# A change to a kernel

A Trainium2 kernel in raw Bass. Each change is traced through the code before it is run; then its result is given, and at the end why.

## The inputs

From the reference program:

~~~python
kernel_name = 'mk_metaformer_d1_conv_nhwc256_r2_0e5ce5'
~~~

The reference program's inputs, by name, type and shape:

~~~text
x: float32 [1, 192, 192, 128]
L0_conv_l_pair: float32 [1, 192, 192, 128]
L0_conv_protein_pair: float32 [1, 192, 192, 128]
L0_conv_inter_pair: float32 [1, 192, 192, 128]
L0_conv_z_mask: float32 [1, 192, 192]
L0_conv_ln_g: float32 [128]
L0_conv_ln_b: float32 [128]
L0_conv_lnc_g: float32 [64]
L0_conv_lnc_b: float32 [64]
L0_conv_Wg1: float32 [128, 64]
L0_conv_bg1: float32 [64]
L0_conv_Wg2: float32 [128, 64]
L0_conv_bg2: float32 [64]
L0_conv_Wg3: float32 [128, 64]
L0_conv_bg3: float32 [64]
L0_conv_W1: float32 [128, 64]
L0_conv_b1: float32 [64]
L0_conv_W2: float32 [128, 64]
L0_conv_b2: float32 [64]
L0_conv_W3: float32 [128, 64]
L0_conv_b3: float32 [64]
L0_conv_Wend: float32 [128, 128]
L0_conv_bend: float32 [128]
L0_conv_Wsum: float32 [64, 128]
L0_conv_bsum: float32 [128]
L0_ffn_Wr: float32 [128, 8]
L0_ffn_br: float32 [8]
L0_ffn_W1: float32 [8, 128, 256]
L0_ffn_b1: float32 [8, 256]
L0_ffn_W2: float32 [8, 256, 128]
L0_ffn_b2: float32 [8, 128]
L0_ffn_gamma: float32 [128]
L0_ffn_beta: float32 [128]
~~~

## The kernel

This version passes the check below. Parts that the changes do not touch are left out, as marked.

~~~python
from contextlib import ExitStack
import concourse.bass as bass
from concourse import mybir
F32 = mybir.dt.float32
F32R = mybir.dt.float32r
I32 = mybir.dt.int32
ALU = mybir.AluOpType
ACT = mybir.ActivationFunctionType
AX = mybir.AxisListType
P = 128
N = 192
CH = 128
# ... lines 13 to 17 left out
HIGH = HALF_A
TPB = LOW + HIGH
NB_HIGH = N - P
CC = 8
NCG = HID // CC
TOKENS = N * N
EXPERTS = 8
FF = 256
NCHUNK = 2 * FF // P
CAPACITY = -(-TOKENS * 5 // (4 * EXPERTS))
EPS5 = 1e-5
# ... lines 29 to 39 stand in the diff
    def link(self, ins):
        self.count += 1
        ins.then_inc(self.sem, 1)
        self.eng.wait_ge(self.sem, self.count)
def load_tiles(eng, dst, src, n, sem, tiles=(0, TPB)):
    lo, hi = tiles
    for t in range(lo, min(hi, LOW), HALF_A):
        eng.dma_start(dst[:, t:t + HALF_A, :],
                      src[bass.ds(BLOCK_A * n + t, HALF_A), 0:P, :].rearrange("a b c -> b a c")).then_inc(sem, 16)
    if hi > LOW:
        for h in range(2):
            eng.dma_start(dst[64 * h:64 * h + 64, LOW:TPB, :],
                          src[bass.ds(BLOCK_A * n + HALF_A * h, HALF_A), P:N, :].rearrange("a b c -> b a c")
                          ).then_inc(sem, 16)
# ... lines 54 to 56 left out
LN_STEPS = 17
def ln_step(nc, dve, step, stepped, before, stats, work, channels, mulv, addv, rstd, shift, plus=0.0):
    v = nc.vector
    mean2, m2, diff, sq, var, t = (work[:, k, :] for k in range(6))
    y = rstd
    if step > 0:
        dve.wait_ge(stepped, before + step)
    if step == 0:
        ins = v.tensor_tensor(work[:, 0:2, :].rearrange("p k w -> p w k"), stats[:, :, 1:3], stats[:, :, 4:6], ALU.add)
    elif step == 1:
        ins = v.tensor_tensor(diff, stats[:, :, 1], stats[:, :, 4], ALU.subtract)
    elif step == 2:
        ins = v.scalar_tensor_tensor(sq, diff, 0.25 * mulv, diff, ALU.mult, ALU.mult)
    elif step == 3:
        ins = v.scalar_tensor_tensor(var, m2, mulv / channels, sq, ALU.mult, ALU.add)
    elif step == 4:
        ins = v.tensor_scalar(var, var, addv, None, ALU.add)
    elif step == 5:
        ins = v.tensor_scalar(t.bitcast(I32), var.bitcast(I32), 1, None, ALU.arith_shift_right)
    elif step == 6:
        ins = v.tensor_scalar(y.bitcast(I32), t.bitcast(I32), -1.0, float(RSQRT_MAGIC), ALU.mult, ALU.add)
    elif step < 16:
        if step % 3 == 1:
            ins = v.tensor_tensor(t, y, y, ALU.mult)
        elif step % 3 == 2:
            ins = v.scalar_tensor_tensor(t, t, -0.5, var, ALU.mult, ALU.mult)
        else:
            ins = v.scalar_tensor_tensor(y, t, 1.5, y, ALU.add, ALU.mult)
    else:
        ins = v.scalar_tensor_tensor(shift, mean2, -0.5, y, ALU.mult, ALU.mult)
    ins.then_inc(stepped, 1)
KINDS_C = 2
TRI_KIND, X2_KIND = 0, 1
def ln_pair_step(nc, dve, step, stepped, before, stats, work, channels, coefs):
    v = nc.vector
    kinds = [k for k in range(KINDS_C) if channels[k]]
    lo, hi = kinds[0], kinds[-1] + 1
    part = lambda ap: ap[:, lo:hi, :].rearrange("p k w -> p (k w)")
    mean2, m2, diff, sq, var, t = (part(work[:, q]) for q in range(6))
    y, shift = part(coefs[:, 0]), part(coefs[:, 1])
    of = stats[:, lo:hi].rearrange("p k w s -> p (k w) s")
    if step > 0:
        dve.wait_ge(stepped, before + step)
    if step == 0:
        ins = v.tensor_tensor(work[:, 0:2, lo:hi, :].rearrange("p q k w -> p (k w) q"), of[:, :, 1:3], of[:, :, 4:6], ALU.add)
    elif step == 1:
        ins = v.tensor_tensor(diff, of[:, :, 1], of[:, :, 4], ALU.subtract)
    elif step == 2:
        ins = v.scalar_tensor_tensor(sq, diff, 0.25, diff, ALU.mult, ALU.mult)
    elif step == 3:
        for k in kinds:
            ins = v.scalar_tensor_tensor(work[:, 4, k, :], work[:, 1, k, :], 1.0 / channels[k], work[:, 3, k, :], ALU.mult, ALU.add)
    elif step == 4:
        ins = v.tensor_scalar(var, var, EPS5, None, ALU.add)
    elif step == 5:
        ins = v.tensor_scalar(t.bitcast(I32), var.bitcast(I32), 1, None, ALU.arith_shift_right)
    elif step == 6:
        ins = v.tensor_scalar(y.bitcast(I32), t.bitcast(I32), -1.0, float(RSQRT_MAGIC), ALU.mult, ALU.add)
    elif step < 16:
        if step % 3 == 1:
            ins = v.tensor_tensor(t, y, y, ALU.mult)
        elif step % 3 == 2:
            ins = v.scalar_tensor_tensor(t, t, -0.5, var, ALU.mult, ALU.mult)
        else:
            ins = v.scalar_tensor_tensor(y, t, 1.5, y, ALU.add, ALU.mult)
    else:
        ins = v.scalar_tensor_tensor(shift, mean2, -0.5, y, ALU.mult, ALU.mult)
    ins.then_inc(stepped, 1)
def setup_parts(nc, d, s, ctx, ps):
    sb = lambda name, shape, dt=F32: ctx.enter_context(nc.sbuf_tensor(name, shape, dt))
    sem = lambda name: ctx.enter_context(nc.semaphore(name))
# ... lines 128 to 137 left out
    loaded, ident_made, const_made = sem("setup_loaded"), sem("ident_made"), sem("const_made")
    folds_made, folded, zm_turned, own = sem("folds_made"), sem("folded"), sem("zm_turned"), sem("setup_own")
# ... lines 140 to 154 left out
    def sync(sp):
        for dst, src in loads[0::2]:
            sp.dma_start(dst, src).then_inc(loaded, 16)
    def scalar(act):
        for dst, src in loads[1::2]:
            act.dma_start(dst, src).then_inc(loaded, 16)
# ... lines 161 to 170 left out
    def vector_first(dve):
        dve.wait_ge(const_made, 3)
        dve.wait_ge(loaded, 16 * n_loads)
        dve.wait_ge(more_loaded, 16 * len(more_loads))
        chain = Chain(dve, own)
        v = nc.vector
        chain.link(v.tensor_tensor(ln_b[:], ln_b[:], ln_g[:], ALU.subtract))
        chain.link(v.tensor_tensor(lnc_b[:], lnc_b[:], lnc_g[:], ALU.subtract))
        v.tensor_scalar(fold[:], zeros[:], ln_b[:, 0:1], 1.0 / CH, ALU.add, ALU.mult).then_inc(folds_made, 1)
        v.tensor_scalar(foldc[:], zeros[0:HID, :], lnc_b[0:HID, 0:1], 1.0 / HID, ALU.add, ALU.mult).then_inc(folds_made, 1)
        chain.link(v.tensor_scalar(bias_row[:, 0:512], bias_row[:, 0:512], 1.0 / CH, None, ALU.mult))
        v.tensor_scalar(bias_row[:, 512:640], bias_row[:, 512:640], 1.0 / HID, None, ALU.mult).then_inc(folds_made, 1)
    def vector(dve):
        v = nc.vector
        dve.wait_ge(folded, 1)
        v.scalar_tensor_tensor(s["w_all"][:], w_raw[:], ln_g[:, 0:1], ps[:, 0, :], ALU.mult, ALU.add)
        dve.wait_ge(folded, 2)
        for h in range(2):
            half = slice(HID * h, HID * h + HID)
            v.scalar_tensor_tensor(s["ws2"][half, CH * h:CH * h + CH], ws_raw[half, :], lnc_g[half, 0:1],
                                   ps[half, 1, 0:CH], ALU.mult, ALU.add)
# ... lines 192 to 198 left out
    def tensor(pe):
        pe.wait_ge(ident_made, 2)
        pe.wait_ge(loaded, 16 * n_loads)
# ... lines 202 to 210 left out
        nc.tensor.matmul(ps[:, 1, 0:CH], foldc[:], ws_raw[0:HID, :], start=True, stop=False)
        nc.tensor.matmul(ps[:, 1, 0:CH], s["ones"][0:1, :], bias_row[:, 512:640], start=False, stop=True).then_inc(folded, 1)
    return sync, scalar, gpsimd, vector_first, vector, tensor, mask_made
PASSES = (("x", 3, 2), ("pp", 1, 4), ("lp", 1, 4), ("ip", 1, 4))
GROUPS_A = []
for _s, (_name, _k, _size) in enumerate(PASSES):
# ... lines 217 to 222 stand in the diff
def share_out(table, first, per, i, ahead, items):
    for k, item in enumerate(items):
# ... lines 225 to 240 stand in the diff
OPERAND_SIZES = [OPERAND + SPARE * (name == "ab1_high") for name in OPERANDS]
OPERAND_AT = {name: sum(OPERAND_SIZES[:k]) + OPERAND_SIZES[k] - OPERAND for k, name in enumerate(OPERANDS)}
def operand_views(flat):
    return {name: flat[:, sum(OPERAND_SIZES[:k]):sum(OPERAND_SIZES[:k + 1])] for k, name in enumerate(OPERANDS)}
def operand_loads(bufs, d, name, g, a_lo, a_hi):
    lo, hi = CC * a_lo, CC * a_hi
    view = lambda name, rows, g: d[name][rows, bass.ds(g, 1), lo:hi].rearrange("b o c -> b (o c)")
    to = lambda rows=slice(0, P), shift=0: bufs[name][rows, lo + shift:hi + shift]
# ... lines 249 to 255 left out
    return [(to(), view({"ab1_low": "s_ab", "pp_low": "s_pp", "ab2_low": "s_ab", "lp_low": "s_lp"}[name], low,
                        g + NCG * (name == "ab2_low")))]
N_LOADS = 9
def project_phase(nc, d, s):
    with ExitStack() as ctx:
        sb = lambda name, shape, dt=F32: ctx.enter_context(nc.sbuf_tensor(name, shape, dt))
# ... lines 262 to 271 stand in the diff
        ip_prod = sb("ip_prod", [P, 4, 4 * HID])
        low_out = [sb("low_ab", [P, 2 * NCG, LOW * CC]), sb("low_pp", [P, NCG, LOW * CC]), sb("low_lp", [P, NCG, LOW * CC])]
# ... lines 274 to 281 stand in the diff
        gated, masked, multiplied = sem("gated"), sem("masked"), sem("multiplied")
        stored = [sem("stored_ab"), sem("stored_pp"), sem("stored_lp")]
        setup = setup_parts(nc, d, s, ctx, psZ[:].rearrange("p a b c -> p (a b) c"))
        setup_sync, setup_scalar, setup_gpsimd, setup_vector_first, setup_vector, setup_tensor, mask_made = setup
        block = ctx.enter_context(nc.Block())
        srcs = [d[name] for name, _, _ in PASSES]
        def ahead(G, step, last):
            if G + step < NG_A:
                return G + step, GROUPS_A[G + step]
            return None if last else (G + step, GROUPS_A[G + step - NG_A])
        def act_share(i, t0):
            return 2 if (i == 1 and t0 < 12) or (i == 3 and t0 == TPB - 4) else 1
        def act_tiles(i, t0, size):
            return list(range(t0, t0 + act_share(i, t0)))
        def pool_tiles(i, t0, size):
            return list(range(t0 + act_share(i, t0), t0 + size))
        def all_blocks(body):
            for n in range(NBLK):
                body(n, n == NBLK - 1)
        @block.sync
        def _(sp):
            def load_operands(names, a_lo, a_hi):
# ... lines 304 to 318 stand in the diff
                        load_operands(OPERANDS[2 * i:2 * i + 2], 0, N - BLOCK_A)
                    if i < 3:
                        sp.wait_ge(multiplied, NG_A * n + PASS_END[i])
                        dst = (d["s_ab"], d["s_pp"], d["s_lp"])[i]
                        sp.dma_start(dst[0:P, :, bass.ds(CC * BLOCK_A * n, CC * BLOCK_A)],
                                     low_out[i][:]).then_inc(stored[i], 16)
                        for h in range(2):
                            sp.dma_start(dst[P:N, :, bass.ds(CC * BLOCK_A * n + CC * HALF_A * h, CC * HALF_A)],
                                         high_out[i][64 * h:64 * h + 64]
                                         ).then_inc(stored[i], 16)
            for n in range(NBLK):
                body(n, n == NBLK - 1)
# ... lines 331 to 342 stand in the diff
        @block.scalar
        def _(act):
            def op(x, r, b):
                return nc.scalar.activation(x, x, ACT.Identity, bias=b, scale=r)
            def copy_turned(n, count, grp):
                i, g, t0, size = grp
                act.wait_ge(turned, NG_A * n + count + 1)
                need(act, projected, NG_A * n + count - 1)
                nc.scalar.copy(xT[:, count % 2, 0:size * P], psT[:, count % 2, 0:size * P]).then_inc(copied, 1)
            def body(n, last):
                for G, (i, g, t0, size) in enumerate(GROUPS_A):
                    norm(act.wait_ge, op, normed_act, n, G, act_tiles, last)
                    nxt = ahead(G, 1, last)
                    if nxt:
                        copy_turned(n, *nxt)
                    k = PASSES[i][1]
                    act.wait_ge(projected, NG_A * n + G + 1)
# ... lines 360 to 363 left out
                    need(act, multiplied, NG_A * n + G - 1)
# ... lines 365 to 369 left out
            copy_turned(0, 0, GROUPS_A[0])
            all_blocks(body)
        @block.gpsimd
        def _(pool):
            def op(x, r, b):
                return nc.gpsimd.tensor_scalar(x, x, r, b, ALU.mult, ALU.add)
            def wait(sem, value):
                wait_by_event(pool, sem, value, pool_passed)
            def times_ab3(n, g):
                pool.wait_ge(multiplied, NG_A * n + AT_IP + g + 1)
                tiles = slice(4 * g, 4 * g + 4)
                nc.gpsimd.tensor_tensor(s["tri"][:, TPB * n + 4 * g:TPB * n + 4 * g + 4, :],
                                        ip_prod[:, g % 4, :].rearrange("p (t c) -> p t c", t=4),
                                        ab3[:, tiles, :], ALU.mult).then_inc(q_made, 1)
            def body(n, last):
                for G, (i, g, t0, size) in enumerate(GROUPS_A):
                    norm(wait, op, normed_pool, n, G, pool_tiles, last)
                    if i == 0:
                        pool.wait_ge(gated, NG_A * n + G + 1)
                        gates = sig[:, G % 2, 0:size * 3 * HID].rearrange("p (t c) -> p t c", t=size)
                        zm = s["mask"][:, bass.ds(TPB * n + t0, size)].unsqueeze(2).broadcast_to([P, size, 3 * HID])
# ... lines 391 to 396 left out
            for G in (-3, -2, -1):
                norm(wait, op, normed_pool, 0, G, pool_tiles, False)
# ... lines 399 to 403 left out
        def _(pe):
# ... lines 405 to 408 left out
            def turn(n, count, grp):
                i, g, t0, size = grp
                pe.wait_ge(normed_act, NG_A * n + count + 1)
                pe.wait_ge(normed_pool, NG_A * n + count + 1)
                need(pe, copied, NG_A * n + count - 1)
                for j in range(size):
                    ins = nc.tensor.transpose(psT[:, count % 2, j * P:j * P + P], tiles_in[i][:, t0 + j, :], s["ident"][:])
                ins.then_inc(turned, 1)
            def body(n, last):
                for G, (i, g, t0, size) in enumerate(GROUPS_A):
                    nxt = ahead(G, 1, last)
                    if nxt:
                        turn(n, *nxt)
                    pe.wait_ge(copied, NG_A * n + G + 1)
                    need(pe, multiplied, NG_A * n + G - 2)
                    for j in range(size):
                        out = psZ[:, G % 3, j, 0:6 * HID] if i == 0 else psZ[:, G % 3, 0, j * P:j * P + P]
                        ins = nc.tensor.matmul(out, xT[:, G % 2, j * P:j * P + P], rhs[i], start=True, stop=True)
                    ins.then_inc(projected, 1)
            turn(0, 0, GROUPS_A[0])
            pe.wait_ge(mask_made, 1)
            all_blocks(body)
# ... lines 431 to 469 stand in the diff
                        dve.wait_ge(gated, NG_A * n + G + 1)
                    if g == 0 and i < 3:
                        need(dve, stored[i], 48 * n)
                    if i == 0 and g % 2 == 0:
                        need(dve, q_made, QG * (n - 1) + g // 2 + 1)
                    if i == 3:
                        need(dve, q_made, QG * n + g - 3)
                    def operand_out(first, by_channel):
                        buf, a, t = (low_out[i], LOW, t0) if t0 < LOW else (high_out[i], HIGH, t0 - LOW)
                        part = buf[:, first:first + NCG]
                        if by_channel:
                            return part.rearrange("p g (c a) -> p g c a", a=a)[:, :, :, t:t + size].rearrange("p g c a -> p a g c")
                        return part.rearrange("p g (a c) -> p g a c", a=a)[:, :, t:t + size, :].rearrange("p g a c -> p a g c")
# ... lines 483 to 492 left out
                    else:
                        z = psZ[:, G % 3, 0, :].rearrange("p (t c) -> p t c", t=size)[:, :, 0:HID]
                        gate = gate[:, 0:size * HID].rearrange("p (t c) -> p t c", t=size)
                        if i < 3:
                            v.tensor_tensor(operand_out(0, i == 1), z.rearrange("p t (g c) -> p t g c", c=CC),
                                            gate.rearrange("p t (g c) -> p t g c", c=CC), ALU.mult).then_inc(multiplied, 1)
# ... lines 499 to 510 stand in the diff
    X, H = 2 * TPB * CH, 8 * CH
    return (shared[:, 0:X].rearrange("p (r t c) -> p r t c", r=2, t=TPB),
            shared[:, X:X + H].rearrange("p (r t c) -> p r t c", r=4, t=2))
def ffn_inputs(s):
    shared = s["shared"]
# ... lines 516 to 518 left out
def triangle_phase(nc, d, s):
    with ExitStack() as ctx:
        sb = lambda name, shape, dt=F32: ctx.enter_context(nc.sbuf_tensor(name, shape, dt))
        sem = lambda name: ctx.enter_context(nc.semaphore(name))
        flats = [s["shared"], sb("operands_odd", [P, sum(OPERAND_SIZES)])]
# ... lines 524 to 533 left out
        loaded = s["operands_loaded"]
        turned, copied, summed, taken = sem("turned_b"), sem("copied_b"), sem("summed_b"), sem("taken_b")
# ... lines 536 to 542 left out
        def _(sp):
            def body(m, last):
                for par in range(2):
                    g = 2 * m + par
                    later = not isinstance(m, int) or m > 0
                    need(sp, summed, CC * (g - 1) if later else 0)
                    if not isinstance(m, int) or g > 0:
                        for name in OPERANDS:
                            for dst, src in operand_loads(sets[par], d, name, g, 0, N):
                                sp.dma_start(dst, src).then_inc(loaded[par], 16)
            loops(sp, body)
            sp.wait_ge(summed, CC * (NCG - 1))
            for p in range(2):
                for k, ch in enumerate(CHUNKS):
                    load_tiles(sp, mix_buffers(s)[0][:, p], d["x"], p, s["loaded_x"][p][k], ch)
        @block.tensor
        def _(pe):
            ident = s["ident"]
            def turn(m, par, q):
                Q = PAIR * par + q
                if q == 0:
                    pe.wait_ge(loaded[par], 16 * N_LOADS * (m + 2 - par))
                need(pe, copied, 2 * PAIR * m + Q - 1)
# ... lines 566 to 571 left out
                ins.then_inc(turned, 1)
            def body(m, last):
                for Q in range(2 * PAIR):
                    par, q = divmod(Q, PAIR)
                    for e in range(2):
# ... lines 577 to 579 left out
                        need(pe, taken, 2 * (2 * CC * m + C - 3))
                        out, turned_ab1 = psO[:, C % 4, :], ab1T[:, Q % 2, e, :]
                        steps = ((turned_ab1[:, 0:P], turned_ab1[:, P:N], pp_low[par][:, :, c, :]),
                                 (lp_low[par][:, 0:P, c], lp_low[par][:, P:N, c], ab2_low[par][:, :, c, :]),
                                 (sta_high[par][:, 0:P, c], sta_high[par][:, P:N, c], mov_high[par][:, :, c, :]))
                        for k, (sta, _, mov) in enumerate(steps):
                            nc.tensor.matmul(out[:, 0:N], sta, mov, start=(k == 0), stop=(k == 2))
                        for k, (_, sta, mov) in enumerate(steps):
                            for h in range(2):
                                part = mov[:, :, HIGH * h:HIGH * h + HIGH] if k < 2 else mov.rearrange("p (n h) a -> p n h a", h=2)[:, :, h, :]
                                ins = nc.tensor.matmul(out[64 * h:64 * h + 64, N:N + N // 2], sta, part,
# ... lines 591 to 594 left out
                        elif e == 0 and not last:
# ... lines 596 to 599 left out
        def _(act):
            def body(m, last):
                for Q in range(2 * PAIR):
                    par, q = divmod(Q, PAIR)
                    act.wait_ge(turned, 2 * PAIR * m + Q + 1)
                    need(act, summed, 2 * (2 * PAIR * m + Q - 1))
# ... lines 606 to 610 left out
        def _(dve):
            tri = s["tri"][:].rearrange("p (n u) c -> p n u c", u=TPB)
            def add(tiles, part):
                nc.vector.tensor_tensor(tiles, part, tiles, ALU.add).then_inc(taken, 1)
            def body(m, last):
                for C in range(2 * CC):
                    dve.wait_ge(summed, 2 * CC * m + C + 1)
                    src = psO[:, C % 4, :]
                    at = bass.ds(2 * CC * m + C, 1)
                    add(tri[:, :, 0:LOW, at].rearrange("p n u o -> p n (u o)"), src[:, 0:N].rearrange("p (n u) -> p n u", u=LOW))
                    add(tri[:, :, LOW:TPB, at].rearrange("p n u o -> p n (u o)"),
                        src[:, N:N + N // 2].rearrange("p (n u) -> p n u", u=HIGH))
# ... lines 623 to 629 stand in the diff
        sem = lambda name: ctx.enter_context(nc.semaphore(name))
        x_in, xh = mix_buffers(s)
        x2 = sb("x2_c", [P, 2, TPB, CH])
        coef_x = sb("coef_x_now", [P, 2, 2, TPB])
        coefs = sb("coefs_c", [P, 2, 2, KINDS_C, TPB])
        coef_t, coef_2 = coefs[:, :, :, TRI_KIND, :], coefs[:, :, :, X2_KIND, :]
        tri_n = sb("tri_n", [P, 4, 2, HID])
        xT, gate, y = sb("xT_c", [P, 2, 3 * P]), sb("end_gate", [P, 2, 2, CH]), sb("y_c", [P, 2, 2, CH])
        stats = sb("stats_c", [P, 2, KINDS_C, TPB, 6])
        stats_t, stats_x = stats[:, :, TRI_KIND], stats[:, :, X2_KIND]
        work = sb("work_c", [P, 6, KINDS_C, TPB])
# ... lines 641 to 643 left out
        chunk_sems = lambda name: [sem(f"{name}_{k}") for k in range(len(CHUNKS))]
# ... lines 645 to 647 left out
        tri_normed_pool, turned, copied, projected, gated, tri_projected = (
            sem(k) for k in ("tri_normed_pool", "turned_c", "copied_c", "projected_c", "gated_c", "tri_projected"))
        tri_normed_act = sem("tri_normed_act")
        statted_t, statted_x, pool_passed = sem("statted_t"), sem("statted_x"), sem("pool_passed_c")
        stepped, shifted_t, coefst_ready, coefs2_ready = (
# ... lines 653 to 679 left out
        def _(sp):
            def slot(m, par, j):
                n = 2 * m + par
                for k, (lo, hi) in enumerate(CHUNKS):
                    if j == hi // 2 - 1:
                        sp.wait_ge(x2_made, PAIRS * n + hi // 2)
                        sp.dma_start(d["s_x2"][bass.ds(n, 1), :, lo * CH:hi * CH].rearrange("o p c -> (o p) c"),
                                     x2[:, par, lo:hi, :].rearrange("p t c -> p (t c)")).then_inc(stored[par][k], 16)
                        if there(m + 1, par):
                            load_tiles(sp, x_in[:, par], d["x"], n + 2, loaded_x[par][k], (lo, hi))
            all_pairs(slot)
            for par in range(2):
                for k in range(len(CHUNKS)):
                    sp.wait_ge(stored[par][k], 16 * NBLK // 2)
        def norm_x(wait, op, sem_out, m, par, j, which):
            n, t = 2 * m + par, 2 * j + which
            k = CHUNK_OF[t]
            if j == 0:
                wait(coefx_ready, n + 1)
            if 2 * j == CHUNKS[k][0]:
                wait(loaded_x[par][k], 16 * CHUNK_DMAS[k] * (m + 1))
            if not isinstance(m, int) or PAIRS * n + j > 3:
                wait(turned, PAIRS * n + j - 3)
            op(xh[:, j % 4, which, :], x_in[:, par, t, :], coef_x[:, par, 0, t:t + 1], coef_x[:, par, 1, t:t + 1]
               ).then_inc(sem_out, 1)
        def norm_tri(wait, op, sem_out, m, par, j, which):
            n, t = 2 * m + par, 2 * j + which
            if j == 0:
                wait(coefst_ready, n + 1)
            if not isinstance(m, int) or PAIRS * n + j > 3:
                wait(turned, PAIRS * n + j - 3)
            op(tri_n[:, j % 4, which, :], s["tri"][:, bass.ds(TPB * n + t, 1), :].rearrange("p o c -> p (o c)"),
               coef_t[:, par, 0, t:t + 1], coef_t[:, par, 1, t:t + 1]).then_inc(sem_out, 1)
        @block.scalar
        def _(act):
            def op(out, x, r, b):
                return nc.scalar.activation(out, x, ACT.Identity, bias=b, scale=r)
            def copy_turned(m, par, j):
                c = PAIRS * (2 * m + par) + j
                act.wait_ge(turned, c + 1)
                need(act, tri_projected, c - 1)
                nc.scalar.copy(xT[:, j % 2, :], psT[:, j % 2, 0:3 * P]).then_inc(copied, 1)
            def slot(m, par, j):
# ... lines 723 to 730 left out
                need(act, y_made, c - 1)
# ... lines 732 to 739 left out
        def _(pool):
            def op(out, x, r, b):
                return nc.gpsimd.tensor_scalar(out, x, r, b, ALU.mult, ALU.add)
            def wait(sem, value):
                wait_by_event(pool, sem, value, pool_passed)
            def slot(m, par, j):
                n = 2 * m + par
                three = after(m, par, j, 3)
                if three:
                    norm_x(wait, op, normed_pool, *three, 1)
                    norm_tri(wait, op, tri_normed_pool, *three, 1)
# ... lines 751 to 756 left out
                nc.gpsimd.tensor_tensor(x2[:, par, 2 * j:2 * j + 2, :], y[:, j % 2], x_in[:, par, 2 * j:2 * j + 2, :],
                                        ALU.add).then_inc(x2_made, 1)
            for j in range(3):
                norm_x(wait, op, normed_pool, 0, 0, j, 1)
                norm_tri(wait, op, tri_normed_pool, 0, 0, j, 1)
            all_pairs(slot)
        @block.tensor
        def _(pe):
            w_end = s["w_all"][:, 6 * HID:6 * HID + CH]
            def turn(m, par, j):
# ... lines 767 to 774 left out
                nc.tensor.transpose(psT[:, j % 2, 2 * P:3 * P], tri_n[:, j % 4].rearrange("p t c -> p (t c)"), s["ident"][:]
                                    ).then_inc(turned, 1)
# ... lines 777 to 810 left out
        def _(dve):
            v = nc.vector
            chain_steps = LN_STEPS + 2
            def coef_x_of(m, par):
                n = 2 * m + par
                v.tensor_copy(coef_x[:, par], s["coef_x"][:, :, bass.ds(TPB * n, TPB)]).then_inc(coefx_ready, 1)
# ... lines 817 to 822 left out
            def coef_step(m, par, step):
                n = 2 * m + par
                before = LN_STEPS * n
                tri_there, x2_there = there(m, par), there(m - 1, par)
                now = coefs[:, par]
                if step < LN_STEPS:
                    if step == 0:
                        if tri_there:
                            dve.wait_ge(statted_t, n + 1)
                        if x2_there:
                            dve.wait_ge(statted_x, n - 1)
                            need(dve, routed, PAIRS * (n - 3) + 2)
                    ln_pair_step(nc, dve, step, stepped, before, stats[:, par], work, (HID if tri_there else 0, CH if x2_there else 0), now)
                elif step == LN_STEPS:
                    dve.wait_ge(stepped, before + LN_STEPS)
                    if tri_there:
                        v.tensor_scalar(now[:, 1, TRI_KIND, :], now[:, 1, TRI_KIND, :], 1.0, None, ALU.add).then_inc(shifted_t, 1)
                    if x2_there:
                        v.tensor_copy(s["coef_2"][:, :, bass.ds(TPB * (n - 2), TPB)], coef_2[:, par]).then_inc(coefs2_ready, 1)
                elif tri_there:
                    dve.wait_ge(shifted_t, n + 1)
                    zm = s["mask"][:, bass.ds(TPB * n, TPB)].unsqueeze(1).broadcast_to([P, 2, TPB])
                    v.tensor_tensor(coef_t[:, par], coef_t[:, par], zm, ALU.mult).then_inc(coefst_ready, 1)
# ... lines 846 to 882 left out
def load_x2(eng, d, s, n, k):
    lo, hi = CHUNKS[k]
    eng.dma_start(s["x2"][:, lo:hi, :].rearrange("p t c -> p (t c)"),
                  d["s_x2"][bass.ds(n, 1), :, lo * CH:hi * CH].rearrange("o p c -> (o p) c")).then_inc(s["x2_loaded"][k], 16)
# ... lines 887 to 889 left out
    ins = nc.vector.tensor_scalar(s["xh_d"][:, g % 2, i, :], s["x2"][:, t, :], r, b, ALU.mult, ALU.add)
    if i == 3:
        ins.then_inc(s["normed_d"], 1)
def route_phase(nc, d, s):
    with ExitStack() as ctx:
        sb = lambda name, shape, dt=F32: ctx.enter_context(nc.sbuf_tensor(name, shape, dt))
        sem = lambda name: ctx.enter_context(nc.semaphore(name))
        E = EXPERTS
# ... lines 898 to 902 left out
        sq = sb("router_squares", [1, 3, E, E])
# ... lines 904 to 911 left out
        loaded, below_made, own, own_a = sem("route_loaded"), sem("below_made"), sem("dve_own_r"), sem("act_exp")
        summed_shift, mean_made, turned, mean_kept, logits = (
# ... lines 914 to 922 left out
        def _(pool):
# ... lines 924 to 928 left out
        def _(sp):
            sp.dma_start(wr[:], d["Wr"]).then_inc(loaded, 16)
            sp.dma_start(br[:], d["br"].rearrange("(o e) -> o e", o=1)).then_inc(loaded, 16)
# ... lines 932 to 947 left out
        def _(pe):
# ... lines 949 to 952 left out
            nc.tensor.matmul(ps[:, 0, 0:1], mean[:], ones[:, 0:1], start=False, stop=True).then_inc(turned, 1)
            pe.wait_ge(mean_kept, 1)
            pe.wait_ge(loaded, 32)
# ... lines 956 to 964 left out
        def _(act):
# ... lines 966 to 972 left out
        def _(dve):
# ... lines 974 to 979 left out
            dve.wait_ge(turned, 1)
# ... lines 981 to 1010 left out
            v.tensor_tensor(scal[:, 5:6], val[:, 1:2], val[:, 0:1], ALU.subtract).then_inc(gap_made, 1)
# ... lines 1012 to 1023 left out
            v.scalar_tensor_tensor(b2_row[:], b2_raw[:, 0, :], w_col[0:1, 0:1], b2_raw[:, 1, :], ALU.mult, ALU.add).then_inc(b2_made, 1)
# ... lines 1025 to 1035 left out
def ffn_phase(nc, d, s):
    with ExitStack() as ctx:
        sb = lambda name, shape, dt=F32: ctx.enter_context(nc.sbuf_tensor(name, shape, dt))
        sem = lambda name: ctx.enter_context(nc.semaphore(name))
# ... lines 1040 to 1045 left out
        stats, work, coef = sb("stats_d", [P, TPB, 6]), sb("work_d", [P, 6, TPB]), sb("coef_d", [P, 2, 2, TPB])
# ... lines 1047 to 1049 left out
        loaded, stored = s["x2_loaded"], [sem(f"stored_out_{i}") for i in range(len(CHUNKS))]
        normed = s["normed_d"]
        turned, copied, raised, gelued, lowered = (sem(f"{k}_d") for k in ("turned", "copied", "raised", "gelued", "lowered"))
# ... lines 1053 to 1055 left out
        statted, stepped = sem("statted_d"), sem("coef_stepped_d")
# ... lines 1057 to 1080 left out
        def _(sp):
            def store(m, par, k):
                n = 2 * m + par
                lo, hi = CHUNKS[k]
                sp.wait_ge(final, NG * n + hi // 4)
                if hi <= LOW:
                    sp.dma_start(d["out"][bass.ds(BLOCK_A * n + lo, hi - lo), 0:P, :].rearrange("a b c -> b a c"),
                                 o_buf[:, lo:hi, :]).then_inc(stored[k], 16)
                else:
                    for h in range(2):
                        sp.dma_start(d["out"][bass.ds(BLOCK_A * n + HALF_A * h, HALF_A), P:N, :].rearrange("a b c -> b a c"),
                                     o_buf[64 * h:64 * h + 64, lo:hi, :]).then_inc(stored[k], 16)
# ... lines 1093 to 1102 left out
            for k in range(len(CHUNKS)):
                sp.wait_ge(stored[k], 16 * CHUNK_DMAS[k] * NBLK)
# ... lines 1105 to 1110 left out
        def _(act):
            def op(out, x, r, b):
                return nc.scalar.activation(out, x, ACT.Identity, bias=b, scale=r)
            def copy_turned(m, par, g):
                act.wait_ge(turned, at(m, par, g) + 1)
                need(act, raised, NCHUNK * (at(m, par, g) - 1))
                nc.scalar.copy(xT_high[:, g % 2, :], psT[:, g % 2, :]).then_inc(copied, 1)
            def slot(m, par, g):
# ... lines 1119 to 1128 left out
                if old:
                    act.wait_ge(stepped, LN_STEPS * (2 * old[0] + old[1] + 1))
# ... lines 1131 to 1135 left out
        def _(pe):
            def turn(m, par, g):
# ... lines 1138 to 1141 left out
                ins.then_inc(turned, 1)
# ... lines 1143 to 1169 left out
        def _(pool):
# ... lines 1171 to 1178 left out
            def add_rows(m, par, g):
# ... lines 1180 to 1182 left out
                nc.gpsimd.tensor_tensor(xb[:, g % 3], xh[:, g % 2], spread(s["b2"][:]), ALU.add).then_inc(xb_made, 1)
                if 4 * g == CHUNKS[k][0]:
                    pool.wait_ge(loaded[k], 16 * (2 * m + par + 1))
                need(pool, final, G - 2 * NG + 1)
                nc.gpsimd.tensor_tensor(x2b[:, par, 4 * g:4 * g + 4, :], x2[:, 4 * g:4 * g + 4, :], spread(s["beta"][:]),
                                        ALU.add).then_inc(x2b_made, 1)
# ... lines 1189 to 1197 left out
        def _(dve):
            v = nc.vector
            def norm(m, par, g, i):
                G = at(m, par, g)
                if i == 0:
                    k = CHUNK_OF[4 * g]
                    if 4 * g == CHUNKS[k][0]:
                        dve.wait_ge(loaded[k], 16 * (2 * m + par + 1))
# ... lines 1206 to 1214 left out
            def stats_of(m, par, g, i):
                if i == 0:
                    dve.wait_ge(v_made, at(m, par, g) + 1)
                ins = v.bn_stats(stats[:, 4 * g + i, :], vv[:, par, 4 * g + i, :])
                if i == 3:
                    ins.then_inc(statted, 1)
            def coef_step(m, par, step):
                n = 2 * m + par
                before = LN_STEPS * n
                if step == 0:
                    dve.wait_ge(statted, NG * (n + 1))
                    need(dve, stepped, before)
                    need(dve, u_made, NG * (n - 1))
                ln_step(nc, dve, step, stepped, before, stats, work, CH, 1.0, EPS5, coef[:, par, 0, :], coef[:, par, 1, :])
            def add_residual(m, par, g):
# ... lines 1230 to 1233 left out
                v.tensor_tensor(vv[:, par, 4 * g:4 * g + 4, :], psY[:, g % 2, :].rearrange("p (t c) -> p t c", t=4), xb[:, g % 3],
                                ALU.add).then_inc(v_made, 1)
            def scale(m, par, g):
                dve.wait_ge(stepped, LN_STEPS * (2 * m + par + 1))
                need(dve, final, at(m, par, g) - 1)
                scale_op(lambda out, x, r, b: v.tensor_scalar(out, x, r, b, ALU.mult, ALU.add), m, par, g, range(2, 4), u_made_dve)
            def finish(m, par, g):
# ... lines 1241 to 1244 left out
                tiles = slice(4 * g, 4 * g + 4)
                v.tensor_tensor(o_buf[:, tiles, :], u[:, g % 2], x2b[:, par, tiles, :], ALU.add).then_inc(final, 1)
            FIRST_STEPS = 7
            def slot(m, par, g):
# ... lines 1249 to 1251 left out
                steps = []
                if g == 1 and whole:
                    steps = list(range(FIRST_STEPS))
                if g == 2 and whole:
                    steps = list(range(FIRST_STEPS, LN_STEPS))
# ... lines 1257 to 1284 left out
def metaformer_kernel(nc, x, l_pair, protein_pair, inter_pair, z_mask, ln_g, ln_b, lnc_g, lnc_b, Wg1, bg1, Wg2, bg2,
# ... lines 1286 to 1296 left out
    with ExitStack() as ctx:
# ... lines 1298 to 1305 left out
        s["x2_loaded"] = [ctx.enter_context(nc.semaphore(f"loaded_d_{k}")) for k in range(len(CHUNKS))]
        s["normed_d"], s["routed"] = (ctx.enter_context(nc.semaphore(k)) for k in ("normed_d", "routed"))
        chunk_sems = lambda name: [ctx.enter_context(nc.semaphore(f"{name}_{k}")) for k in range(len(CHUNKS))]
        s["loaded_x"] = [chunk_sems(f"loaded_xc{par}") for par in range(2)]
        s["operands_loaded"] = [ctx.enter_context(nc.semaphore(f"loaded_{k}")) for k in ("even", "odd")]
        s["shared"] = ctx.enter_context(nc.sbuf_tensor("shared", [P, SPARE + len(PASSES) * TPB * CH], F32))
# ... lines 1312 to 1341 left out
~~~

## The check

Each version is built for the chip and then run in the instruction-level simulator with its race detector on. The run must end, and the outputs must be finite and agree with the reference within bounds. A version can fail by a data race, a semaphore race, a deadlock, NaN or inf, wrong values, a read of memory that it has not written, or a refusal by the build. The simulator fills memory that was never written with NaN and refuses most reads of bytes that still belong to an earlier tile.

## Change 1, to the kernel above

~~~diff
--- before.py
+++ after.py
@@ -29,11 +29,11 @@
 EPS6 = 1e-6
 RSQRT_MAGIC = 0x5F3759DF
 CHUNKS = ((0, 8), (8, 16), (16, 24))
+CHUNK_DMAS = (1, 1, 2)
 def need(eng, sem, value):
     if isinstance(value, int) and value <= 0:
         return
     eng.wait_ge(sem, value)
-LOAD_COUNT = 16 * (2 + 2)
 class Chain:
     def __init__(self, eng, sem):
         self.eng, self.sem, self.count = eng, sem, 0
@@ -217,6 +217,7 @@
     for _g in range(TPB // _size):
         GROUPS_A.append((_s, _g, _g * _size, _size))
 NG_A = len(GROUPS_A)
+PASS_START = [min(i for i, g in enumerate(GROUPS_A) if g[0] == s_) for s_ in range(len(PASSES))]
 PASS_END = [max(i for i, g in enumerate(GROUPS_A) if g[0] == s_) + 1 for s_ in range(len(PASSES))]
 STATS_A = [[] for _ in range(NG_A)]
 COEFS_A = [[] for _ in range(NG_A)]
@@ -225,16 +226,61 @@
         table[first + k // per].append((i, ahead, item))
 QG = TPB // 4
 AT_X, AT_PP, AT_LP, AT_IP = 0, PASS_END[0], PASS_END[1], PASS_END[2]
-share_out(STATS_A, AT_X, 3, 2, 0, range(TPB))
-share_out(STATS_A, AT_X + 8, 3, 3, 0, range(12))
-share_out(STATS_A, AT_PP, 4, 3, 0, range(12, TPB))
-share_out(STATS_A, AT_PP + 3, 2, 0, 1, range(6))
-share_out(STATS_A, AT_LP, 5, 0, 1, range(6, TPB))
-share_out(STATS_A, AT_IP, 4, 1, 1, range(TPB))
-share_out(COEFS_A, AT_X, 4, 1, 0, range(LN_STEPS + 2))
-share_out(COEFS_A, AT_X + 8, 4, 2, 0, range(LN_STEPS + 2))
-share_out(COEFS_A, AT_PP + 3, 7, 3, 0, range(LN_STEPS + 2))
-share_out(COEFS_A, AT_LP + 4, 7, 0, 1, range(LN_STEPS + 2))
+PAIR_PL, PAIR_IX = 0, 1
+PAIR_OF = ((1, 1), (0, 0), (0, 1), (1, 0))
+PAIR_STEPS = LN_STEPS + 2
+LP_EARLY = 14
+FIRST_LP = [[] for _ in range(NG_A)]
+share_out(FIRST_LP, AT_X, 5, 2, 0, range(LP_EARLY))
+share_out(STATS_A, AT_X, 4, 2, 0, range(LP_EARLY, TPB))
+share_out(COEFS_A, AT_X + 3, 4, PAIR_PL, 0, range(PAIR_STEPS))
+share_out(STATS_A, AT_X + 8, 4, 3, 0, range(16))
+share_out(STATS_A, AT_PP, 5, 3, 0, range(16, TPB))
+share_out(STATS_A, AT_PP + 2, 5, 0, 1, range(20))
+share_out(STATS_A, AT_LP, 4, 0, 1, range(20, TPB))
+share_out(COEFS_A, AT_LP, 7, PAIR_IX, 0, range(PAIR_STEPS))
+share_out(STATS_A, AT_LP + 3, 5, 1, 1, range(TPB))
+share_out(STATS_A, AT_IP + 2, 4, 2, 1, range(LP_EARLY))
+def pair_step(nc, dve, step, stepped, before, stats, work, kinds, scales, coefs, ready):
+    v = nc.vector
+    lo, hi = kinds[0], kinds[-1] + 1
+    part = lambda ap: ap[:, lo:hi, :].rearrange("p k w -> p (k w)")
+    mean2, m2, diff, sq, var, t = (part(work[:, q]) for q in range(6))
+    y, shift = part(coefs[:, 0]), part(coefs[:, 1])
+    of = stats[:, lo:hi].rearrange("p k w s -> p (k w) s")
+    if step > 0:
+        dve.wait_ge(stepped, before + step)
+    if step == 0:
+        ins = v.tensor_tensor(work[:, 0:2, lo:hi, :].rearrange("p q k w -> p (k w) q"), of[:, :, 1:3], of[:, :, 4:6], ALU.add)
+    elif step == 1:
+        ins = v.tensor_tensor(diff, of[:, :, 1], of[:, :, 4], ALU.subtract)
+    elif step == 2:
+        ins = v.scalar_tensor_tensor(sq, diff, 0.25, diff, ALU.mult, ALU.mult)
+    elif step == 3:
+        ins = v.scalar_tensor_tensor(var, m2, 1.0 / CH, sq, ALU.mult, ALU.add)
+    elif step == 4:
+        if all(scales[k] == scales[lo] for k in kinds):
+            ins = v.tensor_scalar(var, var, scales[lo][0], scales[lo][1], ALU.mult, ALU.add)
+        else:
+            for k in kinds:
+                ins = v.tensor_scalar(work[:, 4, k, :], work[:, 4, k, :], scales[k][0], scales[k][1], ALU.mult, ALU.add)
+    elif step == 5:
+        ins = v.tensor_scalar(t.bitcast(I32), var.bitcast(I32), 1, None, ALU.arith_shift_right)
+    elif step == 6:
+        ins = v.tensor_scalar(y.bitcast(I32), t.bitcast(I32), -1.0, float(RSQRT_MAGIC), ALU.mult, ALU.add)
+    elif step < 16:
+        if step % 3 == 1:
+            ins = v.tensor_tensor(t, y, y, ALU.mult)
+        elif step % 3 == 2:
+            ins = v.scalar_tensor_tensor(t, t, -0.5, var, ALU.mult, ALU.mult)
+        else:
+            ins = v.scalar_tensor_tensor(y, t, 1.5, y, ALU.add, ALU.mult)
+    elif step == 16:
+        ins = v.scalar_tensor_tensor(shift, mean2, -0.5, y, ALU.mult, ALU.mult)
+    else:
+        v.tensor_scalar(shift, shift, 1.0, None, ALU.add).then_inc(ready, 1)
+        return
+    ins.then_inc(stepped, 1)
 OPERANDS = ("ab1_high", "ab1_low", "pp_low", "ab2_low", "lp_low", "mov_high", "sta_high")
 OPERAND = N * CC
 SPARE = 16
@@ -262,10 +308,11 @@
         sem = lambda name: ctx.enter_context(nc.semaphore(name))
         tiles_in = [s["shared"][:, SPARE + TPB * CH * i:SPARE + TPB * CH * (i + 1)].rearrange("p (t c) -> p t c", t=TPB)
                     for i in range(len(PASSES))]
-        stats = [sb(f"stats_a{i}", [P, TPB, 6]) for i in range(len(PASSES))]
-        work = sb("work_a", [P, 6, TPB])
-        coef = [sb(f"coef_a{i}", [P, 2, TPB]) for i in range(len(PASSES))]
-        coef_spare = sb("coef_spare", [P, 2, TPB])
+        pair_stats = [sb(f"stats_{name}", [P, 2, TPB, 6]) for name in ("pl", "ix")]
+        work = sb("work_a", [P, 6, 2, TPB])
+        pair_coefs = [sb(f"coefs_{name}", [P, 2, 2, TPB]) for name in ("pl", "ix")]
+        stats = [pair_stats[pair][:, k] for pair, k in PAIR_OF]
+        coef = [pair_coefs[pair][:, :, k, :] for pair, k in PAIR_OF]
         xT = sb("xT_a", [P, 2, 4 * P])
         sig = sb("sig_a", [P, 2, 2 * 3 * HID])
         ab3 = sb("ab3_a", [P, TPB, HID])
@@ -274,8 +321,9 @@
         high_out = [sb("high_ab", [P, 2 * NCG, HIGH * CC]), sb("high_pp", [P, NCG, HIGH * CC]), sb("high_lp", [P, NCG, HIGH * CC])]
         psT = ctx.enter_context(nc.psum_tensor("psT_a", [P, 2, 512], F32))
         psZ = ctx.enter_context(nc.psum_tensor("psZ_a", [P, 3, 2, 512], F32))
-        loaded = [sem(f"loaded_{name}") for name, _, _ in PASSES]
-        statted, coefs_ready, own, pool_passed = sem("statted"), sem("coefs_ready"), sem("coef_stepped_a"), sem("pool_passed_a")
+        loaded = [[sem(f"loaded_{name}_{k}") for k in range(len(CHUNKS))] for name, _, _ in PASSES]
+        statted = [sem(f"statted_{name}") for name, _, _ in PASSES]
+        coefs_ready, own, pool_passed = sem("coefs_ready"), sem("coef_stepped_a"), sem("pool_passed_a")
         q_made = sem("q_made")
         normed_act, normed_pool = sem("normed_act"), sem("normed_pool")
         turned, copied, projected = sem("turned"), sem("copied"), sem("projected")
@@ -304,15 +352,20 @@
                 for name in names:
                     for dst, src in operand_loads(s["operands"], d, name, 0, a_lo, a_hi):
                         sp.dma_start(dst, src).then_inc(s["operands_loaded"][0], 16)
-            load_tiles(sp, tiles_in[0], srcs[0], 0, loaded[0])
+            def load_third(i, k, n):
+                load_tiles(sp, tiles_in[i], srcs[i], n, loaded[i][k], CHUNKS[k])
+            for k in range(len(CHUNKS)):
+                load_third(0, k, 0)
             setup_sync(sp)
             for i in range(1, len(PASSES)):
-                load_tiles(sp, tiles_in[i], srcs[i], 0, loaded[i])
+                for k in range(len(CHUNKS)):
+                    load_third(i, k, 0)
             def body(n, last):
                 for i in range(len(PASSES)):
                     if not last:
-                        sp.wait_ge(turned, NG_A * n + PASS_END[i])
-                        load_tiles(sp, tiles_in[i], srcs[i], n + 1, loaded[i])
+                        for k in range(len(CHUNKS)):
+                            sp.wait_ge(turned, NG_A * n + PASS_START[i] + CHUNKS[k][1] // PASSES[i][2])
+                            load_third(i, k, n + 1)
                     else:
                         sp.wait_ge(turned, NG_A * n + PASS_END[i])
                         sp.wait_ge(stored[min(i, 2)], 48 * n)
@@ -331,12 +384,14 @@
             for i in range(3):
                 sp.wait_ge(stored[i], 48 * NBLK)
             load_operands(OPERANDS, N - BLOCK_A, N)
+        def coefs_of(n, i):
+            return 2 * n + (1, 2, 2, 3)[i]
         def norm(wait, engine_op, sem_out, n, G, which, last):
             if ahead(G, 3, last) is None:
                 return
             count, (i, g, t0, size) = ahead(G, 3, last)
             if g == 0:
-                wait(coefs_ready, len(PASSES) * (n + count // NG_A) + i + 1)
+                wait(coefs_ready, coefs_of(n + count // NG_A, i))
             for t in which(i, t0, size):
                 ins = engine_op(tiles_in[i][:, t, :], coef[i][:, 0, t:t + 1], coef[i][:, 1, t:t + 1])
             ins.then_inc(sem_out, 1)
@@ -431,39 +486,38 @@
         @block.vector
         def _(dve):
             v = nc.vector
-            NP = len(PASSES)
-            steps = LN_STEPS + 1
-            def stats_of(n, i, tiles):
-                if tiles[0] == 0:
-                    dve.wait_ge(loaded[i], LOAD_COUNT * (n + 1))
-                for t in tiles:
-                    ins = v.bn_stats(stats[i][:, t, :], tiles_in[i][:, t, :])
-                if tiles[-1] == TPB - 1:
-                    ins.then_inc(statted, 1)
-            def coef_step(n, i, step):
-                before = steps * (NP * n + i)
-                mulv, addv = (1.0 + EPS5, EPS5 * EPS6) if i == 0 else (1.0, EPS5)
+            scales = (((1.0, EPS5), (1.0, EPS5)), ((1.0, EPS5), (1.0 + EPS5, EPS5 * EPS6)))
+            chains = 0
+            def stats_of(n, i, t):
+                for k in range(len(CHUNKS)):
+                    if t == CHUNKS[k][0]:
+                        dve.wait_ge(loaded[i][k], 16 * CHUNK_DMAS[k] * (n + 1))
+                ins = v.bn_stats(stats[i][:, t, :], tiles_in[i][:, t, :])
+                if t == TPB - 1:
+                    ins.then_inc(statted[i], 1)
+            def coef_step(n, pair, step, kinds=(0, 1)):
+                nonlocal chains
                 if step == 0:
-                    dve.wait_ge(statted, NP * n + i + 1)
-                    if i == 0:
-                        need(dve, turned, NG_A * (n - 1) + PASS_END[0])
-                if step < LN_STEPS:
-                    ln_step(nc, dve, step, own, before, stats[i], work, CH, mulv, addv, coef[i][:, 0, :], coef[i][:, 1, :])
-                elif step == LN_STEPS:
-                    dve.wait_ge(own, before + LN_STEPS)
-                    v.tensor_scalar(coef[i][:, 1, :], coef[i][:, 1, :], 1.0, None, ALU.add).then_inc(own, 1)
+                    for k in kinds:
+                        i = PAIR_OF.index((pair, k))
+                        dve.wait_ge(statted[i], n + 1 + (i == 0))
+                if step < PAIR_STEPS - 1:
+                    pair_step(nc, dve, step, own, LN_STEPS * chains, pair_stats[pair], work, kinds, scales[pair], pair_coefs[pair],
+                              coefs_ready)
                 else:
-                    dve.wait_ge(own, before + steps)
-                    v.tensor_copy(s["coef_x"][:, :, bass.ds(TPB * n, TPB)] if i == 0 else coef_spare[:],
-                                  coef[i][:]).then_inc(coefs_ready, 1)
+                    chains += 1
+                    if pair == PAIR_IX and 1 in kinds:
+                        dve.wait_ge(coefs_ready, coefs_of(n + 1, 0))
+                        v.tensor_copy(s["coef_x"][:, :, TPB * (n + 1):TPB * (n + 2)], coef[0])
             def body(n, last):
                 for G, (i, g, t0, size) in enumerate(GROUPS_A):
-                    coefs, tiles = COEFS_A[G], STATS_A[G]
+                    coefs, tiles = COEFS_A[G], STATS_A[G] + (FIRST_LP[G] if n == 0 else [])
                     for k in range(max(len(coefs), len(tiles))):
-                        if k < len(coefs) and not (last and coefs[k][1]):
-                            coef_step(n + coefs[k][1], coefs[k][0], coefs[k][2])
+                        if k < len(coefs):
+                            pair, step = coefs[k][0], coefs[k][2]
+                            coef_step(n, pair, step, (0,) if last and pair == PAIR_IX else (0, 1))
                         if k < len(tiles) and not (last and tiles[k][1]):
-                            stats_of(n + tiles[k][1], tiles[k][0], [tiles[k][2]])
+                            stats_of(n + tiles[k][1], tiles[k][0], tiles[k][2])
                     if i == 0:
                         dve.wait_ge(masked, (TPB // 2) * n + g + 1)
                     else:
@@ -499,12 +553,14 @@
                         else:
                             prod = ip_prod[:, g % 4, :].rearrange("p (t c) -> p t c", t=size)
                             v.tensor_tensor(prod, z, gate, ALU.mult).then_inc(multiplied, 1)
-            stats_of(0, 0, list(range(TPB)))
+            for t in range(TPB):
+                stats_of(0, 0, t)
             setup_vector_first(dve)
-            for k in range(steps + 1):
-                coef_step(0, 0, k)
+            for step in range(PAIR_STEPS):
+                coef_step(-1, PAIR_IX, step, (1,))
             setup_vector(dve)
-            stats_of(0, 1, list(range(TPB)))
+            for t in range(TPB):
+                stats_of(0, 1, t)
             all_blocks(body)
 def mix_buffers(s):
     shared = s["shared"]
@@ -623,7 +679,6 @@
             loops(dve, body)
 PAIRS = TPB // 2
 CHUNK_OF = [k for k, (lo, hi) in enumerate(CHUNKS) for _ in range(lo, hi)]
-CHUNK_DMAS = (1, 1, 2)
 def mix_phase(nc, d, s):
     with ExitStack() as ctx:
         sb = lambda name, shape, dt=F32: ctx.enter_context(nc.sbuf_tensor(name, shape, dt))
~~~

### Trace

1. Hunks in order.
 - `CHUNK_DMAS` moves up and `LOAD_COUNT` goes.
 - `PASS_START` is added.
 - The share tables are redrawn, with `FIRST_LP` and `pair_step` new.
 - `pair_stats`, `work` and `pair_coefs` replace the per-pass buffers.
 - `loaded` becomes 4x3 semaphores, and `statted` becomes one per pass.
 - SP loads by thirds, and reloads wait on `turned` per third.
 - `coefs_of` gives new thresholds for `norm`.
 - In the vector block, `stats_of`, `coef_step`, `body` and the prologue are rewritten.
 - The second `CHUNK_DMAS` line goes.

2. Constants. `CHUNKS` ends at 24, so TPB = 24, and `PASSES` gives 12, 6, 6 and 6 groups. NG_A = 30, PASS_START = 0, 12, 18, 24, AT_PP = 12, AT_LP = 18, AT_IP = 24. PAIR_STEPS = 19. LOW = 16 and HALF_A = 8 follow from the 64-row halves and N = 192 (BLOCK_A = 16, 12 blocks). `load_tiles` for (0,8) issues one DMA, for (8,16) one, and for (16,24) two, which matches `CHUNK_DMAS = (1, 1, 2)`.

3. Reload waits. Is a third overwritten while its tiles are still in use? For x, k=0: `turned >= 30n + 0 + 8//2` = 30n+4, so groups 0..3 (tiles 0..7) are turned. For pp, k=1: 30n + 12 + 4 = 30n+16, covering tiles 0..15. For ip, k=2: 30n+24+6 = 30(n+1). A turn follows `normed_act` and `normed_pool`, and norm follows `coefs_ready`, which follows that pass's stats. Reloads stay behind their readers.

4. Tables by hand.
 - `FIRST_LP`: G0 holds lp tiles 0..4, G1 5..9, G2 10..13.
 - `STATS_A`: G0 lp 14..17; G1 lp 18..21; G2 lp 22, 23.
 - ip tiles 0..15 sit in G8..G11; ip 16..20 in G12; ip 21..23 in G13.
 - x of the next block: 0..19 in G14..G17, and 20..23 in G18.
 - pp ahead: G21..G25. lp ahead 0..13: G26..G29.
 - `COEFS_A`: PAIR_PL steps 0..18 in G3..G7; PAIR_IX 0..6 in G18, 7..13 in G19, 14..18 in G20.

5. Load waits of the stats. `stats_of` waits only where `t == CHUNKS[k][0]`, that is at t = 0, 8 and 16. At n=0, G0 the list is `STATS_A[G] + (FIRST_LP[G] if n == 0 else [])` = 14, 15, 16, 17, 0, 1, 2, 3, 4. The first call is `stats_of(0, 2, 14)`. Tile 14 starts no chunk, so no wait is issued, and `v.bn_stats(stats[i][:, t, :], tiles_in[i][:, t, :])` reads lp tile 14. Who writes it? `load_third(2, 1, 0)` does, a DMA counted on `loaded[2][1]`.

6. Does another wait cover it? The prologue waits `loaded[0][*]`, `loaded[1][*]` and the setup loads. The pp DMAs were issued before the lp ones, so their semaphores say nothing of lp. The Trainium skill's DMA page also says that completion is not FIFO per issuing engine, and that only the full semaphore count shows landed data. At n=0 the first DVE wait on `loaded[2][1]` is at t == 8, in G1. No printed ACT, Pool or PE line waits on `loaded`, and lp norms start at G15. Tiles 14 and 15 are therefore read in G0 with nothing ordering them after their DMA. If the DMA were late, memory not yet written would also be read. This is a data race on every schedule, and it is met in the first group.

7. Later blocks: tiles 0..13 come in G26..G29 of the block before, with the t=8 wait in G28, so tile 14 in the next G0 is covered. The hole exists only at n=0.

8. Stats completion at n=0: `if t == TPB - 1: ins.then_inc(statted[i], 1)` fires at tile 23 in G2. The list there is 22, 23, 10, 11, 12, 13, so tiles 10..13 are written after the increment. `coef_step(0, PAIR_PL, 0)` in G3 waits `statted[2] >= 1` and reads all 24 entries. The skill's VectorE page says that queue order does not make a same-engine read-after-write safe. The DVE operations between give G2's `multiplied` or masked handshakes, and part of those lines is left out; this is a second, weaker suspicion.

9. PAIR_IX chain. The loop runs `coef_step` before `stats_of` at each k. At n=0, G18, k=0: `coef_step(0, PAIR_IX, 0, (0, 1))`. For k=1, `PAIR_OF.index((1, 1))` = 0, so the wait is `statted[0] >= 0 + 1 + 1` = 2. The prologue made it 1. The second increment comes with x tile 23 of block 1, which is `STATS_A[18]` item k=3, behind this wait on the same DVE queue. No other instruction increments `statted[0]`. The vector engine stops there for ever.

10. Could the last block or kinds rescue it? At n=0 `last` is false, so kinds = (0, 1). No. `statted[3] >= 1` was given in G13 and is fine. The hang is certain if the run reaches G18 of block 0.

11. Remaining thresholds. `coefs_ready` is 1 after the prologue (x needs 1), 2 after PL (pp and lp need 2), and 3 after IX (ip needs 3; x of block 1 needs 2+1 = 3). `own` counts 17 per chain, and `LN_STEPS * chains` agrees: step 17 waits before+17 and adds nothing to `own`. `pair_step` step 4 with unequal scales issues two operations and only the last increments; step 3 of the printed `ln_pair_step` has the same shape, and both are of one in-order engine on disjoint columns. The step 5 wait counts only the last, whose finish follows the first's finish in a strict FIFO. This raises nothing ahead of the other finds.

12. Operand legality: `pair_step` slices lie in SBUF with dim 0 as partitions, and (k w) merges contiguous dims. `coef[i]` gives [P,1] columns. `s["coef_x"]` at TPB*(n+1) stays in range, because kind 1 is dropped on the last block.

13. Weighing. Two faults stand whatever the timing: the unordered read of lp tiles 14 and 15 in G0 of block 0, and the self-wait on `statted[0]` in G18 of block 0. The race is executed 18 groups earlier, and a race detector watching the run should report it before the queue stops. If the detector reported only at the end, or saw neither this read nor step 8's as unordered, the hang would be the result. The forecast is a data race, with the hang as the close second.

Verdict before the run: it fails with a data race (chance of passing: 2 in 100).

### Result

The version failed with a data race.

~~~text
RaceCondition: Single-core race (core 0)
READ(shared) without proper synchronization with prior op WRITE(shared) that updates loaded_lp_1 to 16, but this READ only waited on loaded_lp_1 >= 0. The prior op is SDMA packets on HWDGE queue of SP (qSPDynamicHW) engines 0,1,2,3,4,5,6,7,8,9,10,11,12,13,14,15 (#18 on engine 0).
Prior Instruction I-70 :  SP DMACopy out=[dt.float32@shared_set+7184:[[12304, 128], [128, 8], [1, 128]]] in=[dt.float32@in_L0_conv_l_pair_dram_set+196608:[[128, 128], [24576, 8], [1, 128]]] queue=qSPDynamicHW mode=Copy oob_is_err=True cce_op=AluOpType.bypass single_packet=False ant_dge_precooked=True  update:S[loaded_lp_1]+=16
Current Instruction I-8702 : DVE BNStats out=[dt.float32@stats_pl_set+228:[[288, 128], [1, 6]]] in=[dt.float32@shared_set+7952:[[12304, 128], [1, 128]]] 
~~~

## Trying a fix

Steps 5 and 6 found it: I-8702 reads lp tile 14 (7952 - 7184 = 6 * 128, six tiles past tile 8), written by I-70, with `loaded_lp_1` awaited at 0. Tile 14 needs its third's wait; the faults of steps 8 and 9 are mended too.

~~~diff
--- before.py
+++ after.py
@@ -237,6 +237,5 @@
 share_out(STATS_A, AT_X + 8, 4, 3, 0, range(16))
 share_out(STATS_A, AT_PP, 5, 3, 0, range(16, TPB))
-share_out(STATS_A, AT_PP + 2, 5, 0, 1, range(20))
-share_out(STATS_A, AT_LP, 4, 0, 1, range(20, TPB))
+share_out(STATS_A, AT_PP + 2, 6, 0, 1, range(TPB))
 share_out(COEFS_A, AT_LP, 7, PAIR_IX, 0, range(PAIR_STEPS))
 share_out(STATS_A, AT_LP + 3, 5, 1, 1, range(TPB))
@@ -491,5 +490,5 @@
             def stats_of(n, i, t):
                 for k in range(len(CHUNKS)):
-                    if t == CHUNKS[k][0]:
+                    if t == CHUNKS[k][0] or CHUNKS[k][0] < t == LP_EARLY < CHUNKS[k][1]:
                         dve.wait_ge(loaded[i][k], 16 * CHUNK_DMAS[k] * (n + 1))
                 ins = v.bn_stats(stats[i][:, t, :], tiles_in[i][:, t, :])
@@ -512,5 +511,5 @@
             def body(n, last):
                 for G, (i, g, t0, size) in enumerate(GROUPS_A):
-                    coefs, tiles = COEFS_A[G], STATS_A[G] + (FIRST_LP[G] if n == 0 else [])
+                    coefs, tiles = COEFS_A[G], (FIRST_LP[G] if n == 0 else []) + STATS_A[G]
                     for k in range(max(len(coefs), len(tiles))):
                         if k < len(coefs):
~~~

Tile 14 now waits for `loaded[2][1]`, and 16 for the last third. In G2 of block 0 tile 23 comes last, so `statted[2]` covers all 24 tiles. The x tiles of the next block fill G14 to G17, six each, so `statted[0]` reaches n + 2 before G18 waits for it. Reloads of x need only `turned` up to 30n + 12, so no new cycle appears. A fault hidden in left-out lines remains the main risk. Chance of passing: 85 in 100.

The patched version passed the check.

The pass confirms the three hunks together: tile 14 has its own wait, and no hang or early-count fault appeared. It proves no hunk alone, and the patched version was not run on a chip. The patch cures the fault. Elsewhere the added wait only repeats tile 8's. It gives up x statistics spread into G18. The forecast's "need only `turned` up to 30n + 12" is false: from n = 1 on, SP first passes earlier waits, including `multiplied` at 30(n - 1) + 24. That count belongs to the block before, so the conclusion that no new cycle appears stands.

## Why change 1 failed

The deciding rule comes from the code's semaphores and the Trainium skill's DMA page: a DMA's full semaphore count shows that its data has landed, a partial one does not, and the waits on the x, pp and setup DMAs do not show it for lp. The kernel before the change waited for the whole pass at tile 0 through `LOAD_COUNT`, so the order of the later tiles did not matter for the load. A chip could read unlanded bytes too.

The trace in hindsight. The forecast was right, and steps 5 and 6 decided it. Step 6 is false where it says "No printed ACT, Pool or PE line waits on `loaded`": `pe.wait_ge(loaded, 16 * n_loads)` is printed, on the setup semaphore. None of the printed ones waits on `loaded_lp_1`, so the finding stands.

The results do not settle steps 8 and 9: the first run stopped in G0, and the patched version has neither order. Recounted, step 9 holds: G18 waits for `statted[0]` at 2 before item k=3, tile 23, can raise it. Six per group ends x in G17. Step 8's early increment is gone too, since tile 23 comes last in G2. Step 8's handshakes rest partly on left-out lines, and step 2 infers LOW and HALF_A.

To carry over. When a wait sits only at the first item of each chunk and a change splits or concatenates the work lists, write out the actual order in the first block and in a later one. Check that every item comes after some wait for its chunk and that the signal of completion covers every item that its waiter needs. Where the signalling item and the waiting step stand in one queue, the item must come ahead of the step.
